# A change to a kernel

A Trainium2 kernel in raw Bass. Each change is traced through the code before it is run; then its result is given, and at the end why.

## The inputs

From the reference program:

~~~python
kernel_name = 'mk_adj_preln_d2_adj_r2_a67b18'
~~~

The reference program's inputs, by name, type and shape:

~~~text
x: float32 [4096, 128]
adj: float32 [4096, 4096]
L0_gnn_embed: float32 [128, 128]
L0_gnn_layer: float32 [256, 128]
L0_gnn_embed_bias: float32 [128]
L0_gnn_layer_bias: float32 [128]
L1_gnn_beta1: float32 [1]
L1_gnn_beta2: float32 [1]
~~~

## The kernel

This version passes the check below. Parts that the changes do not touch are left out, as marked.

~~~python
import numpy as np
import concourse.bass as bass
import concourse.mybir as mybir
from contextlib import ExitStack
def build(nc, x, adj, adj_t, embed, layer, embed_bias, layer_bias, beta1, beta2, out):
    f32, f16, i32 = mybir.dt.float32, mybir.dt.float16, mybir.dt.int32
    ACT, ALU, AX = mybir.ActivationFunctionType, mybir.AluOpType, mybir.AxisListType
    ts, ds = bass.ts, bass.ds
    N, F = x.shape
    P = 128
    NB = N // P
    CH = 512
    CB = CH // P
    NC = N // CH
    TB = 4
    NT = NB // TB
    SB = 2
    NS = NB // SB
    ER = 2
    LAG = 4
    AW = 2 * F + 1
    XP = 4
    EPS, MAX_TANH, LN_EPS, NORM_EPS, LEAK = 1e-7, 1.0 - 1e-6, 1e-5, 1e-12, 0.3
    TINY = 1e-30
    FS = 256.0
    P_LOG = 15 * float(np.log(2.0))
    BETA_MAX = 4.0
    SERIES = 0.25
    ctx = ExitStack()
    with ctx:
        def sb(name, shape, dt=f32):
            return ctx.enter_context(nc.sbuf_tensor(name, shape, dt))
        def sem(name):
            return ctx.enter_context(nc.semaphore(name))
# ... lines 35 to 38 left out
        p_rings = h_all[:, 0:LAG * SB * CH].bitcast(f16).rearrange("p (s r n) -> p s r n", s=2, r=LAG)
        ph_ring, pl_ring = p_rings[:, 0], p_rings[:, 1]
        set1 = sb("set1", [P, 2 * NB * F + NB])
        v_sb = set1[:, 0:NB * F].rearrange("p (b f) -> p b f", f=F)
# ... lines 43 to 50 left out
        e_ring = work[:, 0:ER * SB * CH].rearrange("p (r n) -> p r n", r=ER)
        m_ring = work[:, ER * SB * CH:(ER + LAG) * SB * CH].rearrange("p (r n) -> p r n", r=LAG)
        adj_rows = work[:, 0:N]
        scr_a = work[:, 0:NB * F].rearrange("p (b f) -> p b f", f=F)
# ... lines 55 to 70 left out
        beta_abs = sb("beta_abs", [P, 2])
        beta_big = sb("beta_big", [P, 2], i32)
        beta_scale = sb("beta_scale", [P, 2])
        beta_bias = sb("beta_bias", [P, 2])
# ... lines 75 to 91 left out
        s_ps = ctx.enter_context(nc.psum_tensor("s_ps", [P, 2, SB * CH], f32))
        acc_ps = ctx.enter_context(nc.psum_tensor("acc_ps", [P, CB, 512], f32))
# ... lines 94 to 100 left out
        w_last_ps = acc_ps[:, 3, :].rearrange("p (b f) -> p b f", f=F)
        xt_before_ps = acc_ps[:, 0, :]
        slot_ps = s_ps[:, 0, 0:CH]
        x_in = [sem(f"x_in{i}") for i in range(XP)]
        embed_in = sem("embed_in")
        weights_in = sem("weights_in")
        consts_made = sem("consts_made")
        tile_in = [sem(f"tile_in{k}") for k in range(NT)]
        agg_tiles = sem("agg_tiles")
        vec = sem("vec")
        asked = sem("asked")
        told = sem("told")
        flags = sem("flags")
        mean_made = sem("mean_made")
        xs_ready = sem("xs_ready")
        h_ready = sem("h_ready")
        web_made = sem("web_made")
        ht_done = sem("ht_done")
        ht_copied = sem("ht_copied")
        g_done = sem("g_done")
        gb_done = sem("gb_done")
        h1_done = sem("h1_done")
        g_copied = sem("g_copied")
        h1_copied = sem("h1_copied")
        v_ready = sem("v_ready")
        bias_part = sem("bias_part")
        at_ready = sem("at_ready")
        w_done = sem("w_done")
        w_read = sem("w_read")
        xn_ready = [sem(f"xn_ready{i}") for i in range(2)]
        xt_done = [sem(f"xt_done{i}") for i in range(2)]
        xt_hi = [sem(f"xt_hi{i}") for i in range(2)]
        xt_lo = [sem(f"xt_lo{i}") for i in range(2)]
        s_done = [sem(f"s_done{i}") for i in range(2)]
        exp_done = [sem(f"exp_done{i}") for i in range(2)]
        mask_done = [sem(f"mask_done{i}") for i in range(2)]
        ph_done = [sem(f"ph_done{i}") for i in range(2)]
        pl_done = [sem(f"pl_done{i}") for i in range(2)]
        pv_done = [sem(f"pv_done{i}") for i in range(2)]
        acc_out = [sem(f"acc_out{i}") for i in range(2)]
        sums_done = [sem(f"sums_done{i}") for i in range(2)]
        sums_out = [sem(f"sums_out{i}") for i in range(2)]
        clamped = [sem(f"clamped{i}") for i in range(2)]
        rows_in = [sem(f"rows_in{i}") for i in range(2)]
        rows_used = [sem(f"rows_used{i}") for i in range(2)]
        sm_done = [sem(f"sm_done{i}") for i in range(2)]
        sm_read = [sem(f"sm_read{i}") for i in range(2)]
        neg_done = [sem(f"neg_done{i}") for i in range(2)]
        neg_ready = [sem(f"neg_ready{i}") for i in range(2)]
        shift_ready = [sem(f"shift_ready{i}") for i in range(2)]
        max_step = [sem(f"max_step{i}") for i in range(2)]
        out_ready = sem("out_ready")
        stored = sem("stored")
        adj_tiles = adj_t.rearrange("(t b p) i -> t p b i", b=TB, p=P)
        x_v = x.rearrange("(b p) f -> p b f", p=P)
        out_v = out.rearrange("(b p) f -> p b f", p=P)
        adj_v = adj.rearrange("(b p) j -> b p j", p=P)
        def wait(eng, s, value):
            if not isinstance(value, int) or value > 0:
                eng.wait_ge(s, value)
        class Chain:
            def __init__(self, eng, s):
                self.eng, self.s, self.base, self.n = eng, s, 0, 0
            def __call__(self, ins):
                ins.then_inc(self.s, 1)
                self.n += 1
                self.eng.wait_ge(self.s, self.base + self.n)
        def over_f(ap):
            return ap.unsqueeze(2).to_broadcast([P, ap.shape[1], F])
        def over_b(ap, b):
            return ap.unsqueeze(1).to_broadcast([P, b, F])
        def c_last(c):
            return isinstance(c, int) and c == NC - 1
        PAUSES = 12
        LAST_SOURCES = (NC - 1) * CB // SB
        assert PAUSES < LAST_SOURCES
        ASKS_CHUNK = 6
        ASKS_ROWS = (3, 1)
        block = ctx.enter_context(nc.Block())
        @block.sync
        def _(sp):
            for i in range(XP):
                sp.dma_start(x_sb[:, ts(i, NB // XP), :], x_v[:, ts(i, NB // XP), :]).then_inc(x_in[i], 16)
            def load(k, c):
                sp.dma_start(ring[:, k, :, :], adj_tiles[k, :, :, ds(c * CH, CH)]).then_inc(tile_in[k], 16)
            for k in range(NT):
                load(k, 0)
            with sp.Fori(1, NC) as c:
                for k in range(NT):
                    sp.wait_ge(agg_tiles, (c - 1) * NT + (k + 1))
                    load(k, c)
            for la in range(2):
                for k in range(NT):
                    if la == 0:
                        sp.wait_ge(agg_tiles, (NC - 1) * NT + (k + 1))
                    else:
                        sp.wait_ge(mask_done[0], (NC - 1) * NS + 2 * k + 2)
                    load(k, 0)
                with sp.Fori(1, NC) as c:
                    for k in range(NT):
                        sp.wait_ge(mask_done[la], (c - 1) * NS + (2 * k + 2))
                        load(k, c)
        @block.gpsimd
        def _(pool):
            pool.memset(ident[:, :], 0.0).then_inc(consts_made, 1)
            pool.memset(ones[:, :], 1.0).then_inc(consts_made, 1)
            pool.memset(ones_h[:, :], 1.0).then_inc(consts_made, 1)
            pool.memset(p_log[:, :], P_LOG).then_inc(consts_made, 1)
            pool.wait_ge(consts_made, 4)
            pool.affine_select(out=ident[:, :], in_=ident[:, :], compare_op=ALU.not_equal, fill=1.0,
                               base=0, pattern=[[-1, P]], channel_multiplier=1).then_inc(consts_made, 1)
            pool.wait_ge(h1_done, NC)
            pool.memset(src[0][:, :, 2 * F:AW], FS).then_inc(consts_made, 1)
            pool.wait_ge(xn_ready[0], NC)
            pool.wait_ge(agg_tiles, NC * NT)
            pool.memset(src[1][:, :, 2 * F:AW], FS).then_inc(consts_made, 1)
            pool.wait_ge(flags, 1)
            for la in range(2):
                with pool.If(pool.value_load(beta_big[0:1, la:la + 1]) != 0):
                    if la == 0:
                        pool.wait_ge(xt_lo[0], NC)
                    else:
                        pool.wait_ge(pl_done[0], NC * NS)
                        pool.wait_ge(ph_done[0], NC * NS)
                    pool.dma_start(adj_rows, adj_v[0, :, :]).then_inc(rows_in[la], 16)
                    with pool.Fori(1, NB) as b:
                        pool.wait_ge(rows_used[la], b)
                        pool.dma_start(adj_rows, adj_v[ds(b, 1), :, :].rearrange("o p j -> p (o j)"))\
                            .then_inc(rows_in[la], 16)
            with pool.Fori(0, NC) as c:
                pool.wait_ge(out_ready, c + 1)
                pool.dma_start(out_v[:, ds(c * CB, CB), :], x_sb[:, ds(c * CB, CB), :]).then_inc(stored, 16)
            pool.wait_ge(stored, 16 * NC)
        @block.tensor
        def _(pe):
            pe.wait_ge(consts_made, 5)
            pe.wait_ge(embed_in, 16 * 2)
            def h_transposes(r):
                pe.wait_ge(h_ready, r + 1)
                wait(pe, ht_copied, r - 1)
                for b in range(CB):
                    last = nc.tensor.transpose(ht_ps[r % 2][:, ts(b, P)], h_sb[:, r * CB + b, :], ident[:, :])
                last.then_inc(ht_done, 1)
            h_transposes(0)
            for r in range(NC):
                if r + 1 < NC:
                    h_transposes(r + 1)
                pe.wait_ge(ht_copied, r + 1)
                wait(pe, g_copied, r - 1)
                for b in range(CB):
                    last = nc.tensor.matmul(g_ps[r % 2][:, b, :], ht_sb[:, ts(r * CB + b, P)], w1[:, 0:F],
                                            start=True, stop=True)
                last.then_inc(g_done, 1)
            pe.wait_ge(web_made, 1)
            for b in range(NB):
                last = nc.tensor.matmul(gb_ps[:, b:b + 1], ht_sb[:, ts(b, P)], web[:, :], start=True, stop=True)
            last.then_inc(gb_done, 1)
            pe.wait_ge(weights_in, 16 * 5)
            pe.wait_ge(g_copied, NC)
            for r in range(NC):
                wait(pe, h1_copied, r - 3)
                for b in range(CB):
                    last = nc.tensor.matmul(h1_ps[r % 4][:, b, :], ht_sb[:, ts(r * CB + b, P)], w1[:, F:2 * F],
                                            start=True, stop=True)
                last.then_inc(h1_done, 1)
            def layer_product(w_ps):
                for b in range(CB):
                    nc.tensor.matmul(w_ps[:, b, :], at_sb[:, ts(b, P)], w2[:, :], start=True, stop=True)
                for b in range(CB):
                    last = nc.tensor.matmul(n_ps[:, b:b + 1], at_sq[:, ts(b, P)], ones[:, 0:1],
                                            start=True, stop=True)
                last.then_inc(w_done, 1)
            def transposes(la, out_ps):
                for b in range(CB):
                    last = nc.tensor.transpose(out_ps[:, ts(b, P)], t3[:, b, :], ident[:, :])
                last.then_inc(xt_done[la], 1)
            def aggregate(c, parity, prev, prev2):
                agg = acc_ps[:, parity, :]
                for k in range(NT):
# ... lines 280 to 284 left out
                        if not prev:
                            pe.wait_ge(v_ready, jb + 1)
                        last = nc.tensor.matmul(agg, v_sb[:, jb, :], ring[:, k, b, :],
                                                start=jb == 0, stop=jb == NB - 1)
                    last.then_inc(agg_tiles, 1)
                    if prev and k == 0:
                        pe.wait_ge(at_ready, c)
                        wait(pe, w_read, c - 1)
                        layer_product(w_ps)
                    if prev2 and k == 3:
                        pe.wait_ge(xn_ready[0], c - 1)
                        transposes(0, xt_ps)
            aggregate(0, 0, False, False)
            aggregate(1, 1, True, False)
            with pe.Fori(1, NC // 2) as c2:
                aggregate(c2 * 2, 0, True, True)
                aggregate(c2 * 2 + 1, 1, True, True)
            def last_products():
                pe.wait_ge(at_ready, NC)
                layer_product(w_last_ps)
                pe.wait_ge(xn_ready[0], NC - 1)
                transposes(0, xt_before_ps)
            HI, LO = 0, 1
            PAIRS = ((HI, HI), (HI, LO), (LO, HI))
            def scores(la, c, t, shifted):
                slot_free = clamped[la] if shifted else exp_done[la]
                wait(pe, slot_free, c * NS + (t - 1))
                if shifted and t == 0:
                    pe.wait_ge(shift_ready[la], c + 1)
                for u in range(SB):
                    o = s_ps[:, t % 2, ts(u, CH)]
                    for a, b in PAIRS:
                        last = nc.tensor.matmul(o, xt[la][:, a, ts(t * SB + u, P)], xt[la][:, b, ds(c * CH, CH)],
                                                start=(a, b) == (HI, HI), stop=(a, b) == PAIRS[-1] and not shifted)
                    if shifted:
                        last = nc.tensor.matmul(o, ones[0:NB, :], neg_rows[:, :, :].rearrange("b c p -> b (c p)"),
                                                start=False, stop=True)
                last.then_inc(s_done[la], 1)
            def weighted_sum(la, c, t):
                pe.wait_ge(pl_done[la], c * NS + (t + 1))
                if t == 0:
                    wait(pe, acc_out[la], c)
                for u in range(SB):
                    jb = t * SB + u
                    for b in range(CB):
                        col = ts(u * CB + b, P)
                        nc.tensor.matmul(acc_ps[:, b, 0:AW], ph_ring[:, t % LAG, col], src[la][:, jb, :],
                                         start=jb == 0, stop=False)
                        last = nc.tensor.matmul(acc_ps[:, b, F:AW], pl_ring[:, t % LAG, col],
                                                src[la][:, jb, F:AW], start=False, stop=jb == NB - 1)
                last.then_inc(pv_done[la], 1)
            def row_maxima(la):
                def block_row(b):
                    for j in range(NC):
                        wait(pe, sm_read[la], b * NC + j)
                        for n, (p, q) in enumerate(PAIRS):
                            last = nc.tensor.matmul(s_ps[:, 0, 0:CH], xt[la][:, p, ds(b * P, P)],
                                                    xt[la][:, q, ts(j, CH)], start=n == 0, stop=n == 2)
                        last.then_inc(sm_done[la], 1)
                block_row(0)
                with pe.Fori(1, NB) as b:
                    block_row(b)
                pe.wait_ge(neg_ready[la], 1)
                nc.tensor.transpose(s_ps[0:NB, 1, 0:P], ext[:, :], ident[:, :]).then_inc(neg_done[la], 1)
                pe.wait_ge(neg_ready[la], 2)
            def chunk(la, c, first, shifted):
                joined = la == 0 and first and not shifted
                for t in range(NS):
                    if joined and t == 1:
                        last_products()
                    if joined and t == LAG:
                        pe.wait_ge(w_read, NC)
                        pe.wait_ge(xt_lo[0], NC - 1)
                    if joined and t == LAST_SOURCES:
                        pe.wait_ge(exp_done[0], t - 1)
                        pe.wait_ge(xn_ready[0], NC)
                        transposes(0, slot_ps)
                    if t >= LAG:
                        weighted_sum(la, c, t - LAG)
                    elif t and not first:
                        weighted_sum(la, c - 1, NS - LAG + t)
                    if joined and t == LAST_SOURCES:
                        pe.wait_ge(xt_lo[0], NC)
                    scores(la, c, t, shifted)
                if la == 0 or first:
                    pe.wait_ge(clamped[la] if shifted else exp_done[la], c * NS + (NS - 1))
                if first:
                    for jb in range(NB):
                        last = nc.tensor.matmul(s_ps[:, 0, 0:AW], ones_h[:, :], src[la][:, jb, :],
                                                start=jb == 0, stop=jb == NB - 1)
                    last.then_inc(sums_done[la], 1)
                elif la == 0:
                    pe.wait_ge(xn_ready[1], c)
                    transposes(1, slot_ps)
                weighted_sum(la, c, NS - LAG)
                if first:
                    pe.wait_ge(sums_out[la], 1)
                elif la == 0:
                    pe.wait_ge(xt_lo[1], c)
            def attention(la, shifted):
                if la == 0 and shifted:
                    last_products()
                    pe.wait_ge(xn_ready[0], NC)
                    transposes(0, slot_ps)
                    pe.wait_ge(xt_lo[0], NC)
                if shifted:
                    row_maxima(la)
                chunk(la, 0, True, shifted)
                with pe.Fori(1, NC) as c:
                    chunk(la, c, False, shifted)
                for t in range(1, LAG):
                    weighted_sum(la, NC - 1, NS - LAG + t)
                if la == 0:
                    pe.wait_ge(xn_ready[1], NC)
                    transposes(1, slot_ps)
            pe.wait_ge(flags, 1)
            for la in range(2):
                if la == 0:
                    pe.wait_ge(w_read, NC - 1)
                    pe.wait_ge(xt_lo[0], NC - 2)
                else:
                    pe.wait_ge(xt_lo[1], NC)
                pe.wait_ge(consts_made, 6 + la)
                with pe.If(pe.value_load(beta_big[0:1, la:la + 1]) == 0):
                    attention(la, False)
                with pe.Else():
                    attention(la, True)
        @block.scalar
        def _(act):
            act.dma_start(w1[:, 0:F], embed).then_inc(embed_in, 16)
            act.dma_start(eb[:, :], embed_bias.rearrange("(a f) -> a f", a=1).to_broadcast([P, F]))\
                .then_inc(embed_in, 16)
            for dst, s in ((w1[:, F:2 * F], layer[0:F, :]), (w2[:, :], layer[F:2 * F, :]),
# ... lines 418 to 422 left out
            def on(func, dst, s, **kw):
                asks[1] += 1
                act.wait_ge(asked, asks[0] + asks[1])
                nc.scalar.activation(dst, s, func, **kw).then_inc(told, 1)
            def log_terms(z, plus, minus):
                on(ACT.Ln, plus, z, bias=1.0)
                on(ACT.Ln, minus, z, bias=1.0, scale=-1.0)
            def sm(i, w):
                return small[:, i, 0:w]
            def relu(r):
                act.wait_ge(xs_ready, r + 1)
                nc.scalar.activation(h_sb[:, ts(r, CB), :], scr_b[:, ts(r, CB), :], ACT.Relu).then_inc(h_ready, 1)
            def g_out(r):
                act.wait_ge(g_done, r + 1)
                for b in range(CB):
                    q = r * CB + b
                    nc.scalar.activation(h1_sb[:, q, :], g_ps[r % 2][:, b, :], ACT.Square,
                                         accum_out=small[:, 10, q:q + 1])
                nc.scalar.activation(scr_a[:, ts(r, CB), :], g_ps[r % 2], ACT.Copy).then_inc(g_copied, 1)
            def h1_out(r):
                act.wait_ge(h1_done, r + 1)
                if r == 0:
                    act.wait_ge(g_copied, NC)
                nc.scalar.activation(h1_sb[:, ts(r, CB), :], h1_ps[r % 4], ACT.Copy).then_inc(h1_copied, 1)
# ... lines 447 to 463 left out
            def split_columns(la, c, ps):
                act.wait_ge(xt_done[la], c + 1)
                nc.scalar.activation(xt[la][:, 0, ds(c * CH, CH)], ps, ACT.Copy).then_inc(xt_hi[la], 1)
            def gnn_chunk(c, parity, first, pause=None):
                pause = pause or (lambda i: None)
                act.wait_ge(agg_tiles, c * NT + NT)
                if first:
                    act.wait_ge(h1_copied, NC)
                else:
                    act.wait_ge(w_done, c)
                nc.scalar.activation(at_sq, acc_ps[:, parity, :], ACT.Square)
# ... lines 475 to 493 left out
            def turn(c, parity, first, pause=None):
                asks[0], asks[1] = c * ASKS_CHUNK + start, 0
                gnn_chunk(c, parity, first, pause)
                assert asks[1] == ASKS_CHUNK
            turn(0, 0, True)
            turn(1, 1, False)
            with act.Fori(1, NC // 2 - 1) as c2:
                turn(c2 * 2, 0, False)
                turn(c2 * 2 + 1, 1, False)
            turn(NC - 2, 0, False)
            asks_gnn = start + NC * ASKS_CHUNK
            def exps(la, c, t, shifted):
                if shifted:
                    act.wait_ge(clamped[la], c * NS + (t + 1))
                    nc.scalar.activation(e_ring[:, t % ER, :], e_ring[:, t % ER, :], ACT.Exp,
                                         bias=p_log[:, 0:1]).then_inc(exp_done[la], 1)
                    return
                act.wait_ge(s_done[la], c * NS + (t + 1))
                wait(act, mask_done[la], c * NS + (t + 1 - ER))
                nc.scalar.activation(e_ring[:, t % ER, :], s_ps[:, t % 2, :], ACT.Exp,
                                     bias=beta_bias[:, la:la + 1], scale=beta_scale[:, la:la + 1])\
                    .then_inc(exp_done[la], 1)
            def p_hi(la, c, t):
                act.wait_ge(mask_done[la], c * NS + (t + 1))
                wait(act, pv_done[la], c * NS + (t + 1 - LAG))
                nc.scalar.activation(ph_ring[:, t % LAG, :], m_ring[:, t % LAG, :], ACT.Copy)\
                    .then_inc(ph_done[la], 1)
            def sums_leave(la, c):
                act.wait_ge(pv_done[la], c * NS + NS)
                nc.scalar.activation(accs[:, :, :], acc_ps[:, :, 0:AW], ACT.Copy).then_inc(acc_out[la], 1)
            def ask_of(la, c, n):
                act.wait_ge(asked, c * ASKS_ROWS[la] + (asks_la[la] + n + 1))
            def averages(la, c):
                ask_of(la, c, 0)
                for b in range(CB):
                    last = nc.scalar.activation(t1[:, b, :], t2[:, b, :], ACT.Copy, scale=small[:, 0, b:b + 1])
                last.then_inc(told, 1)
            def squares(c):
                ask_of(0, c, 1)
                for b in range(CB):
                    last = nc.scalar.activation(t2[:, b, :], t1[:, b, :], ACT.Square,
                                                accum_out=small[:, 2, b:b + 1])
                last.then_inc(told, 1)
            def rows_hi(c):
                nc.scalar.activation(src[1][:, ds(c * CB, CB), F:2 * F], t1[:, :, :], ACT.Copy, scale=FS)\
                    .then_inc(told, 1)
            def normalised(c):
                ask_of(0, c, 2)
                for b in range(CB):
                    last = nc.scalar.activation(t3[:, b, :], t1[:, b, :], ACT.Copy, scale=small[:, 1, b:b + 1])
                last.then_inc(xn_ready[1], 1)
            def chunk(la, c, first, shifted, t0=0):
                for t in range(t0, NS):
                    if la == 0 and first and not shifted and t == LAST_SOURCES:
                        split_columns(0, NC - 1, slot_ps)
# ... lines 549 to 568 left out
            def between(i):
                exps(0, 0, i + 1, False)
                if i >= 0:
                    p_hi(0, 0, i)
            def attention(la, shifted):
                if la == 0 and shifted:
                    turn(NC - 1, 1, False)
                    split_columns(0, NC - 1, slot_ps)
                if la == 0 and not shifted:
                    turn(NC - 1, 1, False, between)
                    chunk(0, 0, True, False, PAUSES + 1)
                else:
                    chunk(la, 0, True, shifted)
                with act.Fori(1, NC) as c:
                    chunk(la, c, False, shifted)
                p_hi(la, NC - 1, NS - 1)
                sums_leave(la, NC - 1)
                averages(la, NC - 1)
                if la == 0:
                    squares(NC - 1)
                    rows_hi(NC - 1)
                    normalised(NC - 1)
                    split_columns(1, NC - 1, slot_ps)
            asks_la = [asks_gnn, asks_gnn + NC * ASKS_ROWS[0]]
            act.wait_ge(flags, 1)
            for la in range(2):
                with act.If(act.value_load(beta_big[0:1, la:la + 1]) == 0):
                    attention(la, False)
                with act.Else():
                    attention(la, True)
        @block.vector
        def _(dve):
            step = Chain(dve, vec)
            answers, asks = [0, 0], [0]
            V = nc.vector
            def ask(ins, n=1):
                ins.then_inc(asked, n)
                asks[0] += n
                dve.wait_ge(asked, answers[0] + asks[0])
            def answered(n=1):
                answers[1] += n
                dve.wait_ge(told, answers[0] + answers[1])
            def sm(i, w):
                return small[:, i, 0:w]
            def total(dst, s):
                step(V.tensor_reduce(dst, s, axis=AX.X, op=ALU.add))
            def inv_sqrt(y, v, t):
                step(V.tensor_scalar(y.bitcast(i32), v.bitcast(i32), 1, None, ALU.logical_shift_right))
                step(V.tensor_scalar(y.bitcast(i32), y.bitcast(i32), -1.0, float(0x5F3759DF), ALU.mult, ALU.add))
                for _ in range(3):
                    step(V.tensor_tensor(t, y, y, ALU.mult))
                    step(V.scalar_tensor_tensor(t, t, -0.5, v, ALU.mult, ALU.mult))
                    step(V.scalar_tensor_tensor(y, t, 1.5, y, ALU.add, ALU.mult))
            def norm(n, rn, squares, eps, w):
                v, t = sm(14, w), sm(15, w)
                step(V.tensor_scalar(v, squares, TINY, None, ALU.max))
                inv_sqrt(rn, v, t)
                V.tensor_tensor(n, rn, v, ALU.mult)
                step(V.tensor_scalar(rn, rn, 1.0 / eps, None, ALU.min))
                step(V.tensor_scalar(n, n, eps, None, ALU.max))
            def atanh_over(c, n, rn, w):
# ... lines 630 to 636 left out
                answered(2)
                step(V.tensor_tensor(lp, lp, lm, ALU.subtract))
                step(V.scalar_tensor_tensor(s, lp, -0.5, s, ALU.mult, ALU.add))
                step(V.tensor_scalar(u, z, SERIES, None, ALU.is_lt))
# ... lines 641 to 662 left out
            def blocks(r):
                return range(r * CB, (r + 1) * CB)
# ... lines 665 to 675 left out
            for r in range(NC):
                for b in blocks(r):
                    ins = V.tensor_scalar(scr_b[:, b, :], x_sb[:, b, :], mean_var[:, b, 0:1], small[:, 1, b:b + 1],
                                          ALU.subtract, ALU.mult)
                ins.then_inc(xs_ready, 1)
            dve.wait_ge(xs_ready, NC)
# ... lines 682 to 725 left out
            step(V.tensor_scalar(beta_nsign[:, :], beta_sign[:, :], -1.0, None, ALU.mult))
            V.tensor_scalar(beta_big[:, :], beta_abs[:, :], BETA_MAX, None, ALU.is_gt).then_inc(flags, 1)
            assert asks[0] == answers[1]
            start = answers[1]
            steps_start = step.n
            def split_columns(la, c, ps):
                dve.wait_ge(xt_hi[la], c + 1)
                V.tensor_tensor(xt[la][:, 1, ds(c * CH, CH)], ps, xt[la][:, 0, ds(c * CH, CH)], ALU.subtract)\
                    .then_inc(xt_lo[la], 1)
            def gnn_chunk(c, first, pause=None):
                pause = pause or (lambda i: None)
                w_in = w_last_ps if c_last(c) else w_ps
                rows = ds(c * CB, CB)
                both, squares = slice(CB, 2 * CB), small[:, 2, 0:2 * CB]
# ... lines 740 to 792 left out
                for b in range(CB):
                    ins = V.tensor_scalar(t2[:, b, :], t1[:, b, :], mean_var[:, b, 0:1], None, ALU.subtract)
                step(ins)
                pause(8)
                for b in range(CB):
                    ins = V.scalar_tensor_tensor(t3[:, b, :], t2[:, b, :], 0.0, t2[:, b, :], ALU.max, ALU.mult,
                                                 accum_out=small[:, 2, CB + b:CB + b + 1])
                step(ins)
                pause(9)
                step(V.tensor_scalar(squares, squares, TINY, None, ALU.max))
                inv_sqrt(sm(1, 2 * CB), squares, sm(3, 2 * CB))
                pause(10)
                for b in range(CB):
                    ins = V.tensor_scalar(t2[:, b, :], t2[:, b, :], 0.0, small[:, 1, b:b + 1], ALU.max, ALU.mult)
                ask(ins)
                V.tensor_tensor(sm(0, CB), small[:, 1, both], small[:, 2, both], ALU.mult)
                pause(11)
                answered(2)
                step(V.scalar_tensor_tensor(src[0][:, rows, 0:F], t2[:, :, :], FS, src[0][:, rows, F:2 * F],
                                            ALU.mult, ALU.subtract))
                step(V.tensor_tensor(sm(0, CB), sm(0, CB), sm(1, CB), ALU.mult))
                step(V.tensor_scalar(sm(0, CB), sm(0, CB), NORM_EPS, None, ALU.max))
                step(V.reciprocal(sm(1, CB), sm(0, CB)))
                for b in range(CB):
                    ins = V.tensor_scalar(t3[:, b, :], t2[:, b, :], small[:, 1, b:b + 1], FS, ALU.mult, ALU.mult)
                ins.then_inc(xn_ready[0], 1)
            STEPS = 80
            def gnn_turn(c, first, pause=None):
                step.base, step.n = c * STEPS + steps_start, 0
                answers[0], answers[1], asks[0] = c * ASKS_CHUNK + start, 0, 0
                gnn_chunk(c, first, pause)
                assert step.n == STEPS and answers[1] == ASKS_CHUNK, (step.n, answers[1])
            gnn_turn(0, True)
            with dve.Fori(1, NC - 1) as c:
                gnn_turn(c, False)
            steps_gnn = steps_start + NC * STEPS
            asks_gnn = start + NC * ASKS_CHUNK
            tile_base = [16 * NC * (1 + la) for la in range(2)]
            def clamp(la, c, t):
                dve.wait_ge(s_done[la], c * NS + (t + 1))
                wait(dve, mask_done[la], c * NS + (t + 1 - ER))
                V.tensor_scalar(e_ring[:, t % ER, :], s_ps[:, t % 2, :], beta_scale[:, la:la + 1], 0.0,
                                ALU.mult, ALU.min).then_inc(clamped[la], 1)
            def mask(la, c, t):
                k, half_tile = t * SB // TB, t * SB % TB
                dve.wait_ge(exp_done[la], c * NS + (t + 1))
                if half_tile == 0:
                    dve.wait_ge(tile_in[k], 16 * c + (tile_base[la] + 16))
                wait(dve, pl_done[la], c * NS + (t + 1 - LAG))
                V.scalar_tensor_tensor(m_ring[:, t % LAG, :], ring[:, k, half_tile:half_tile + SB, :]
                                       .rearrange("p b i -> p (b i)"), 0.0, e_ring[:, t % ER, :],
                                       ALU.is_gt, ALU.mult).then_inc(mask_done[la], 1)
            def p_lo(la, c, t):
                dve.wait_ge(ph_done[la], c * NS + (t + 1))
                wait(dve, pv_done[la], c * NS + (t + 1 - LAG))
                V.tensor_tensor(pl_ring[:, t % LAG, :], m_ring[:, t % LAG, :], ph_ring[:, t % LAG, :],
                                ALU.subtract).then_inc(pl_done[la], 1)
            def averages(la, c):
                step.base, step.n = c * ROWS[la] + steps_la[la], 0
                den = accs[:, :, 2 * F]
                dve.wait_ge(acc_out[la], c + 1)
                V.tensor_scalar(zero[:, :], den, 0.0, None, ALU.is_equal)
                step(V.tensor_scalar(sm(1, CB), den, TINY, None, ALU.max))
                step(V.reciprocal(sm(0, CB), sm(1, CB)))
                V.tensor_tensor(t2[:, :, :], accs[:, :, 0:F], accs[:, :, F:2 * F], ALU.add).then_inc(asked, 1)
            def leaky(la, c):
                dve.wait_ge(told, c * TOLD_ROWS[la] + (told_la[la] + 1))
                for b in range(CB):
                    ins = V.scalar_tensor_tensor(t1[:, b, :], mean_row[:, :], zero[:, b:b + 1], t1[:, b, :],
                                                 ALU.mult, ALU.add)
                step(ins)
                ins = V.scalar_tensor_tensor(t1[:, :, :], t1[:, :, :], LEAK, t1[:, :, :], ALU.mult, ALU.max)
                if la == 0:
                    ins.then_inc(asked, 1)
                else:
                    step(ins)
                    rows = ds(c * CB, CB)
                    V.tensor_tensor(x_sb[:, rows, :], x_sb[:, rows, :], t1[:, :, :], ALU.add).then_inc(out_ready, 1)
            def rows_lo(c):
                rows = ds(c * CB, CB)
                dve.wait_ge(told, c * TOLD_ROWS[0] + (told_la[0] + 3))
                V.scalar_tensor_tensor(src[1][:, rows, 0:F], t1[:, :, :], FS, src[1][:, rows, F:2 * F],
                                       ALU.mult, ALU.subtract)
            NORM_PARTS = 13
            def norm_part(la_c, i):
                v, y, w = sm(2, CB), sm(1, CB), sm(3, CB)
                if i == 0:
                    dve.wait_ge(told, la_c * TOLD_ROWS[0] + (told_la[0] + 2))
                else:
                    dve.wait_ge(vec, la_c * ROWS[0] + (steps_la[0] + ROWS[0] - NORM_PARTS + 1 + i))
                if i == 0:
                    ins = V.tensor_scalar(v, v, TINY, None, ALU.max)
                elif i == 1:
                    ins = V.tensor_scalar(y.bitcast(i32), v.bitcast(i32), 1, None, ALU.logical_shift_right)
                elif i == 2:
                    ins = V.tensor_scalar(y.bitcast(i32), y.bitcast(i32), -1.0, float(0x5F3759DF),
                                          ALU.mult, ALU.add)
                elif i == NORM_PARTS - 1:
                    V.tensor_scalar(y, y, 1.0 / NORM_EPS, FS, ALU.min, ALU.mult).then_inc(asked, 1)
                    return
                elif i % 3 == 0:
                    ins = V.tensor_tensor(w, y, y, ALU.mult)
                elif i % 3 == 1:
                    ins = V.scalar_tensor_tensor(w, w, -0.5, v, ALU.mult, ALU.mult)
                else:
                    ins = V.scalar_tensor_tensor(y, w, 1.5, y, ALU.add, ALU.mult)
                ins.then_inc(vec, 1)
                step.n += 1
            ROWS = (3 + NORM_PARTS - 1, 4)
            TOLD_ROWS = (3, 1)
            steps_la = [steps_gnn, steps_gnn + NC * ROWS[0]]
            told_la = [asks_gnn, asks_gnn + NC * TOLD_ROWS[0]]
            def chunk(la, c, first, shifted, t0=0):
                for t in range(t0, NS):
                    between = la == 0 and not first
                    if la == 0 and first and not shifted and t == LAST_SOURCES:
                        split_columns(0, NC - 1, slot_ps)
                    if between and t == NS - 1:
                        split_columns(1, c - 1, slot_ps)
                    if shifted:
                        if t == 0 and not first:
                            shift_rows(la, c)
                        clamp(la, c, t)
                    mask(la, c, t)
                    if between and LAG + 3 <= t <= LAG + 8:
                        norm_part(c - 1, 2 * (t - LAG - 3))
                    if t:
                        p_lo(la, c, t - 1)
                    elif not first:
                        p_lo(la, c - 1, NS - 1)
                    if not first and t == LAG - 1:
                        averages(la, c - 1)
                    if not first and t == LAG + 1:
                        leaky(la, c - 1)
                    if between and LAG + 3 <= t <= LAG + 8:
                        norm_part(c - 1, 2 * (t - LAG - 3) + 1)
                    if between and t == LAG + 8:
                        norm_part(c - 1, NORM_PARTS - 1)
                    if between and t == LAG + 9:
                        rows_lo(c - 1)
                if first:
                    dve.wait_ge(sums_out[la], 1)
                    V.tensor_tensor(mean_row[:, :], fallback[:, 0:F], fallback[:, F:2 * F], ALU.add)\
                        .then_inc(mean_made, 1)
                    dve.wait_ge(mean_made, la + 1)
                    V.tensor_scalar(mean_row[:, :], mean_row[:, :], 1.0 / (N * FS), None, ALU.mult)
                else:
                    assert step.n == ROWS[la], step.n
            def shift_rows(la, c):
                wait(dve, s_done[la], c * NS)
                V.tensor_tensor(neg_rows[:, :, :], neg_t[:, :].unsqueeze(1).to_broadcast([NB, CB, P]),
                                ident[0:NB, ds(c * CB, CB)].unsqueeze(2).to_broadcast([NB, CB, P]),
                                ALU.mult).then_inc(shift_ready[la], 1)
            def row_maxima(la):
                with dve.Fori(0, NB) as b:
                    dve.wait_ge(rows_in[la], b * 16 + 16)
                    for j in range(NC):
                        V.tensor_scalar(t1[:, :, :].rearrange("p b f -> p (b f)"), adj_rows[:, ts(j, CH)],
                                        0.0, -1e9, ALU.is_le, ALU.mult).then_inc(max_step[la], 1)
                        dve.wait_ge(max_step[la], b * (2 * NC) + (2 * j + 1))
                        dve.wait_ge(sm_done[la], b * NC + (j + 1))
                        V.scalar_tensor_tensor(t2[:, :, :].rearrange("p b f -> p (b f)"), s_ps[:, 0, 0:CH],
                                               beta_sign[:, la:la + 1], t1[:, :, :].rearrange("p b f -> p (b f)"),
                                               ALU.mult, ALU.add).then_inc(max_step[la], 1)
                        dve.wait_ge(max_step[la], b * (2 * NC) + (2 * j + 2))
                        V.tensor_reduce(ext8[:, j:j + 1], t2[:, :, :].rearrange("p b f -> p (b f)"),
                                        axis=AX.X, op=ALU.max).then_inc(sm_read[la], 1)
                    dve.wait_ge(sm_read[la], b * NC + NC)
                    V.tensor_reduce(ext[:, ds(b, 1)], ext8[:, :], axis=AX.X, op=ALU.max).then_inc(rows_used[la], 1)
                dve.wait_ge(rows_used[la], NB)
                V.tensor_scalar(ext[:, :], ext[:, :], -2.0 * FS ** 2, beta_nsign[:, la:la + 1],
                                ALU.max, ALU.mult).then_inc(neg_ready[la], 1)
                dve.wait_ge(neg_done[la], 1)
                V.tensor_copy(neg_t[:, :], s_ps[0:NB, 1, 0:P]).then_inc(neg_ready[la], 1)
                dve.wait_ge(neg_ready[la], 2)
            def between(i):
                mask(0, 0, i)
                if i:
                    p_lo(0, 0, i - 1)
            def attention(la, shifted):
                if la == 0 and shifted:
                    gnn_turn(NC - 1, False)
                    split_columns(0, NC - 1, slot_ps)
                if shifted:
                    row_maxima(la)
                    shift_rows(la, 0)
                if la == 0 and not shifted:
                    gnn_turn(NC - 1, False, between)
                    chunk(0, 0, True, False, PAUSES)
                else:
                    chunk(la, 0, True, shifted)
                with dve.Fori(1, NC) as c:
                    chunk(la, c, False, shifted)
                p_lo(la, NC - 1, NS - 1)
                averages(la, NC - 1)
                leaky(la, NC - 1)
                if la == 0:
                    for i in range(NORM_PARTS):
                        norm_part(NC - 1, i)
                    rows_lo(NC - 1)
                    split_columns(1, NC - 1, slot_ps)
            dve.wait_ge(flags, 1)
            for la in range(2):
                with dve.If(dve.value_load(beta_big[0:1, la:la + 1]) == 0):
                    attention(la, False)
                with dve.Else():
                    attention(la, True)
def kernel(x, adj, L0_gnn_embed, L0_gnn_layer, L0_gnn_embed_bias, L0_gnn_layer_bias, L1_gnn_beta1, L1_gnn_beta2):
    import concourse.bacc as bacc
    from concourse.bass_utils import run_bass_kernel_spmd
    arrays = {"x": x, "adj": adj, "adj_t": np.asarray(adj).T, "embed": L0_gnn_embed, "layer": L0_gnn_layer,
              "embed_bias": L0_gnn_embed_bias, "layer_bias": L0_gnn_layer_bias,
              "beta1": L1_gnn_beta1, "beta2": L1_gnn_beta2}
    arrays = {f"in_{k}": np.ascontiguousarray(a) for k, a in arrays.items()}
    nc = bacc.Bacc("TRN2", target_bir_lowering=False, num_devices=1)
    args = [nc.dram_tensor(k, a.shape, mybir.dt.float32, kind="ExternalInput").ap() for k, a in arrays.items()]
    out = nc.dram_tensor("out_0", arrays["in_x"].shape, mybir.dt.float32, kind="ExternalOutput").ap()
    build(nc, *args, out)
    return run_bass_kernel_spmd(nc, [arrays], core_ids=[0]).results[0]["out_0"]
~~~

## The check

Each version is built for the chip and then run in the instruction-level simulator with its race detector on. The run must end, and the outputs must be finite and agree with the reference within bounds. A version can fail by a data race, a semaphore race, a deadlock, NaN or inf, wrong values, a read of memory that it has not written, or a refusal by the build. The simulator fills memory that was never written with NaN and refuses most reads of bytes that still belong to an earlier tile.

## Change 1, to the kernel above

~~~diff
--- before.py
+++ after.py
@@ -136,6 +136,7 @@
         mask_done = [sem(f"mask_done{i}") for i in range(2)]
         ph_done = [sem(f"ph_done{i}") for i in range(2)]
         pl_done = [sem(f"pl_done{i}") for i in range(2)]
+        pl_early = sem("pl_early")
         pv_done = [sem(f"pv_done{i}") for i in range(2)]
         acc_out = [sem(f"acc_out{i}") for i in range(2)]
         sums_done = [sem(f"sums_done{i}") for i in range(2)]
@@ -165,6 +166,11 @@
                 ins.then_inc(self.s, 1)
                 self.n += 1
                 self.eng.wait_ge(self.s, self.base + self.n)
+        def wait_p_lo(eng, la, n, joined):
+            if joined and n <= PAUSES:
+                wait(eng, pl_early, n)
+            else:
+                wait(eng, pl_done[la], n)
         def over_f(ap):
             return ap.unsqueeze(2).to_broadcast([P, ap.shape[1], F])
         def over_b(ap, b):
@@ -211,10 +217,16 @@
                                base=0, pattern=[[-1, P]], channel_multiplier=1).then_inc(consts_made, 1)
             pool.wait_ge(h1_done, NC)
             pool.memset(src[0][:, :, 2 * F:AW], FS).then_inc(consts_made, 1)
+            pool.wait_ge(flags, 1)
+            with pool.If(pool.value_load(beta_big[0:1, 0:1]) == 0):
+                for t in range(PAUSES):
+                    pool.wait_ge(ph_done[0], t + 1)
+                    wait(pool, pv_done[0], t + 1 - LAG)
+                    pool.tensor_tensor(pl_ring[:, t % LAG, :], m_ring[:, t % LAG, :], ph_ring[:, t % LAG, :],
+                                       ALU.subtract).then_inc(pl_early, 1)
             pool.wait_ge(xn_ready[0], NC)
             pool.wait_ge(agg_tiles, NC * NT)
             pool.memset(src[1][:, :, 2 * F:AW], FS).then_inc(consts_made, 1)
-            pool.wait_ge(flags, 1)
             for la in range(2):
                 with pool.If(pool.value_load(beta_big[0:1, la:la + 1]) != 0):
                     if la == 0:
@@ -320,8 +332,8 @@
                         last = nc.tensor.matmul(o, ones[0:NB, :], neg_rows[:, :, :].rearrange("b c p -> b (c p)"),
                                                 start=False, stop=True)
                 last.then_inc(s_done[la], 1)
-            def weighted_sum(la, c, t):
-                pe.wait_ge(pl_done[la], c * NS + (t + 1))
+            def weighted_sum(la, c, t, joined=False):
+                wait_p_lo(pe, la, c * NS + (t + 1), joined)
                 if t == 0:
                     wait(pe, acc_out[la], c)
                 for u in range(SB):
@@ -360,7 +372,7 @@
                         pe.wait_ge(xn_ready[0], NC)
                         transposes(0, slot_ps)
                     if t >= LAG:
-                        weighted_sum(la, c, t - LAG)
+                        weighted_sum(la, c, t - LAG, joined)
                     elif t and not first:
                         weighted_sum(la, c - 1, NS - LAG + t)
                     if joined and t == LAST_SOURCES:
@@ -376,7 +388,7 @@
                 elif la == 0:
                     pe.wait_ge(xn_ready[1], c)
                     transposes(1, slot_ps)
-                weighted_sum(la, c, NS - LAG)
+                weighted_sum(la, c, NS - LAG, joined)
                 if first:
                     pe.wait_ge(sums_out[la], 1)
                 elif la == 0:
@@ -833,20 +845,20 @@
                 wait(dve, mask_done[la], c * NS + (t + 1 - ER))
                 V.tensor_scalar(e_ring[:, t % ER, :], s_ps[:, t % 2, :], beta_scale[:, la:la + 1], 0.0,
                                 ALU.mult, ALU.min).then_inc(clamped[la], 1)
-            def mask(la, c, t):
+            def mask(la, c, t, joined=False):
                 k, half_tile = t * SB // TB, t * SB % TB
                 dve.wait_ge(exp_done[la], c * NS + (t + 1))
                 if half_tile == 0:
                     dve.wait_ge(tile_in[k], 16 * c + (tile_base[la] + 16))
-                wait(dve, pl_done[la], c * NS + (t + 1 - LAG))
+                wait_p_lo(dve, la, c * NS + (t + 1 - LAG), joined)
                 V.scalar_tensor_tensor(m_ring[:, t % LAG, :], ring[:, k, half_tile:half_tile + SB, :]
                                        .rearrange("p b i -> p (b i)"), 0.0, e_ring[:, t % ER, :],
                                        ALU.is_gt, ALU.mult).then_inc(mask_done[la], 1)
-            def p_lo(la, c, t):
+            def p_lo(la, c, t, n=1):
                 dve.wait_ge(ph_done[la], c * NS + (t + 1))
                 wait(dve, pv_done[la], c * NS + (t + 1 - LAG))
                 V.tensor_tensor(pl_ring[:, t % LAG, :], m_ring[:, t % LAG, :], ph_ring[:, t % LAG, :],
-                                ALU.subtract).then_inc(pl_done[la], 1)
+                                ALU.subtract).then_inc(pl_done[la], n)
             def averages(la, c):
                 step.base, step.n = c * ROWS[la] + steps_la[la], 0
                 den = accs[:, :, 2 * F]
@@ -913,11 +925,11 @@
                         if t == 0 and not first:
                             shift_rows(la, c)
                         clamp(la, c, t)
-                    mask(la, c, t)
+                    mask(la, c, t, t0 > 0)
                     if between and LAG + 3 <= t <= LAG + 8:
                         norm_part(c - 1, 2 * (t - LAG - 3))
-                    if t:
-                        p_lo(la, c, t - 1)
+                    if t > t0:
+                        p_lo(la, c, t - 1, 1 + t0 if t == t0 + 1 else 1)
                     elif not first:
                         p_lo(la, c - 1, NS - 1)
                     if not first and t == LAG - 1:
@@ -966,9 +978,7 @@
                 V.tensor_copy(neg_t[:, :], s_ps[0:NB, 1, 0:P]).then_inc(neg_ready[la], 1)
                 dve.wait_ge(neg_ready[la], 2)
             def between(i):
-                mask(0, 0, i)
-                if i:
-                    p_lo(0, 0, i - 1)
+                mask(0, 0, i, True)
             def attention(la, shifted):
                 if la == 0 and shifted:
                     gnn_turn(NC - 1, False)
~~~

### Trace

1. Hunks in order.
 - New semaphore `pl_early`.
 - New helper `wait_p_lo`: `pl_early` where `joined and n <= PAUSES`, else `pl_done[la]`.
 - gpsimd: `pool.wait_ge(flags, 1)` moves above the `src[1]` memset; a new `If` on `beta_big[0:1, 0:1]` holds 12 subtracts `m_ring - ph_ring -> pl_ring`, each incrementing `pl_early`.
 - PE: `weighted_sum` gains `joined`, passed at two calls in `chunk`.
 - DVE: `mask` gains `joined`; `p_lo` gains an increment `n`; `chunk` uses `t > t0` and a jump of `1 + t0`; `between` loses its `p_lo`.

2. Sizes. The kernel sets LAG=4, SB=2, CH=512, CB=4. `w_last_ps` splits 512 columns into CB blocks of F, so F=128. `PAUSES < LAST_SOURCES` with LAST_SOURCES=(NC-1)*2 needs NC at least 8; NC=8 fits `ext8` and the asserts, giving NB=32, NS=16, LAST_SOURCES=14. The counts below need only NS=16.

3. Who makes each low part in the joined first chunk? Pool makes t=0..11. DVE's `between(i)` for i=0..11 now runs `mask` only. `chunk(0, 0, True, False, PAUSES)` has t0=12: at t=12, `t > t0` is false and `first` holds, so nothing is made; at t=13, `p_lo(12)` with n=13; t=14 makes 13, t=15 makes 14; chunk c=1 at t=0 makes 15. All 16 are covered once.

4. Does `pl_done[0]` keep its count? It stands at 0 until `p_lo(12)` adds 13, giving 13 = 12+1. Then 14, 15, 16 follow. Waits in c=1: `mask` t=0 asks 16+1-4=13, which means the DVE read of `m_ring` slot 0 at t=12 is complete. Final value is NC*NS=128, as the pool's `pl_done[0], NC * NS` wait needs. An increment above 1 on a compute instruction already occurs through `ask(ins, n)`. In the shifted branch t0=0, so at t=1 the increment is `1 + 0` = 1; counts there are unchanged.

5. PE waits. `weighted_sum(0,0,0)` at t=4 waits `pl_early` 1; t=15 runs `weighted_sum(11)` with `pl_early` 12; the later `weighted_sum(la, c, NS - LAG, joined)` has n=13, so `pl_done[0]` 13, which is `p_lo(12)`. Sums 13..15 run in c=1 with `joined` false, waiting 14..16. When c is a register, `joined and n <= PAUSES` short-circuits before any comparison. Each wait names the semaphore its producer increments.

6. Does the pool read finished data? For t it waits `ph_done[0] >= t+1`. ACT's `p_hi(t)` waits `mask_done >= t+1`, so `m_ring` slot t%4 is written by then and `ph_ring` too. At t=0 no unwritten byte is read.

7. Could the pool overwrite `pl_ring` under PE? It waits `pv_done[0]` t-3: t=4 needs 1, t=11 needs 8. PE reads of t-4 are finished by then, since the Trainium skill (TensorE page) says matmuls complete in program order and the increment is on the last one. That slot is free.

8. Could `m_ring` be overwritten while the pool reads? `mask(t)` waits `pl_early >= t-3`: t=4 needs 1, t=12 needs 9, t=15 needs 12, and the largest n is 12, so `pl_early` serves every joined mask. `pl_early` also follows `ph_done`, which closes ACT's read of the same slot. For `ph_ring`, `p_hi(t)` waits `pv_done` t-3; PE had waited `pl_early` t-3 before that sum, so the pool's read is complete. Slot handover from pool to DVE: `p_lo(12)` writes slot 0, last written by pool t=8, behind `pv_done >= 9`. `p_lo(15)` needs 12. No pair is left open.

9. Eight Q7 cores: the GPSIMD page warns that a Pool instruction may read stale bytes that another core wrote in the preceding Pool instruction. The subtract is elementwise on the same partitions and its inputs come from ACT and DVE. Completion, and so the increment, waits for all eight cores. The hazard is absent.

10. Operands: all three are SBUF views; no PSUM, which GpSimd cannot access. Output fp16, inputs fp32 and fp16, as the DVE instruction had. Free size is 1024 on each. `ALU.subtract` elementwise is ordinary work.

11. `pl_ring` lies in `h_all`; are earlier readers of those bytes finished? The pool waited `h1_done` NC, after all PE transposes of `h_sb`, and `ph_done` follows ACT and DVE work up to the mask. The other views of `h_all` are in left-out lines; the first write of this ring was previously reached behind the same `ph_done`.

12. Does moving the `flags` wait, or the loop, stall something? `flags` comes from DVE's startup, before any `gnn_turn`. The PE wait `consts_made >= 6` for la=0 is met by the `src[0]` memset, still ahead of the loop. The `src[1]` memset (count 7) comes later, but its first consumer waits 7 before la=1. Its own waits are kept, so a later write there has no unguarded reader. The rows branch follows as before, and the value of `beta_big` is ready at both loads.

13. Is there a cycle? Pool t needs `ph_done` t+1 and `pv_done` t-3. ACT at `between(i)` needs mask i and `pv_done` i-3. DVE mask i needs exp i and low part i-4. PE step t needs low part t-4, then scores t. At t=4 PE also needs `w_read` NC and `xt_lo` NC-1; DVE reaches those no later than before, because it now waits for low part i-4 where it formerly also waited `ph_done` i inside `p_lo(i-1)`. At t=14 PE waits `xn_ready[0]` NC, at the end of the turn; DVE mask 11 needs exp 11, from scores 11, before that point. Every dependency points to an earlier t. The exact pause positions, and part of ACT's `chunk`, are left out and not guessed at.

14. Step accounting: `p_lo` used neither `step` nor `ask`, so STEPS=80 and ASKS_CHUNK=6 are untouched by its removal. `wait_p_lo` refers to `PAUSES`, assigned before any call.

15. Weighing: no fault found. The riskiest new access is the pool's read of `m_ring` against DVE's `mask` four steps later, closed by `wait_p_lo(dve, la, c * NS + (t + 1 - LAG), joined)`. The jump to 13 matches the handover. The version should pass.

Verdict before the run: it passes the check (chance of passing: 88 in 100).

### Result

The version passed the check.

## Why change 1 passed

A near version failed with a semaphore race:

~~~text
SemaphoreRace: DVE (I-7620) increments semaphore 152:pl_done0 from 12 to 13 and is not ordered after PE (I-1160)'s wait for it >= 11, which can be met by Pool (I-366) (incremented it to 11) and also by this update: on hardware the wait may pass after either.
~~~

From that version to this one (the hunks that bear on the fault; 3 others are left out):

~~~diff
--- before.py
+++ after.py
@@ -166,4 +167,9 @@
                 self.n += 1
                 self.eng.wait_ge(self.s, self.base + self.n)
+        def wait_p_lo(eng, la, n, joined):
+            if joined and n <= PAUSES:
+                wait(eng, pl_early, n)
+            else:
+                wait(eng, pl_done[la], n)
         def over_f(ap):
             return ap.unsqueeze(2).to_broadcast([P, ap.shape[1], F])
@@ -218,5 +224,5 @@
                     wait(pool, pv_done[0], t + 1 - LAG)
                     pool.tensor_tensor(pl_ring[:, t % LAG, :], m_ring[:, t % LAG, :], ph_ring[:, t % LAG, :],
-                                       ALU.subtract).then_inc(pl_done[0], 1)
+                                       ALU.subtract).then_inc(pl_early, 1)
             pool.wait_ge(xn_ready[0], NC)
             pool.wait_ge(agg_tiles, NC * NT)
@@ -327,6 +333,6 @@
                                                 start=False, stop=True)
                 last.then_inc(s_done[la], 1)
-            def weighted_sum(la, c, t):
-                pe.wait_ge(pl_done[la], c * NS + (t + 1))
+            def weighted_sum(la, c, t, joined=False):
+                wait_p_lo(pe, la, c * NS + (t + 1), joined)
                 if t == 0:
                     wait(pe, acc_out[la], c)
@@ -367,5 +373,5 @@
                         transposes(0, slot_ps)
                     if t >= LAG:
-                        weighted_sum(la, c, t - LAG)
+                        weighted_sum(la, c, t - LAG, joined)
                     elif t and not first:
                         weighted_sum(la, c - 1, NS - LAG + t)
@@ -840,18 +846,18 @@
                 V.tensor_scalar(e_ring[:, t % ER, :], s_ps[:, t % 2, :], beta_scale[:, la:la + 1], 0.0,
                                 ALU.mult, ALU.min).then_inc(clamped[la], 1)
-            def mask(la, c, t):
+            def mask(la, c, t, joined=False):
                 k, half_tile = t * SB // TB, t * SB % TB
                 dve.wait_ge(exp_done[la], c * NS + (t + 1))
                 if half_tile == 0:
                     dve.wait_ge(tile_in[k], 16 * c + (tile_base[la] + 16))
-                wait(dve, pl_done[la], c * NS + (t + 1 - LAG))
+                wait_p_lo(dve, la, c * NS + (t + 1 - LAG), joined)
                 V.scalar_tensor_tensor(m_ring[:, t % LAG, :], ring[:, k, half_tile:half_tile + SB, :]
                                        .rearrange("p b i -> p (b i)"), 0.0, e_ring[:, t % ER, :],
                                        ALU.is_gt, ALU.mult).then_inc(mask_done[la], 1)
-            def p_lo(la, c, t):
+            def p_lo(la, c, t, n=1):
                 dve.wait_ge(ph_done[la], c * NS + (t + 1))
                 wait(dve, pv_done[la], c * NS + (t + 1 - LAG))
                 V.tensor_tensor(pl_ring[:, t % LAG, :], m_ring[:, t % LAG, :], ph_ring[:, t % LAG, :],
-                                ALU.subtract).then_inc(pl_done[la], 1)
+                                ALU.subtract).then_inc(pl_done[la], n)
             def averages(la, c):
                 step.base, step.n = c * ROWS[la] + steps_la[la], 0
@@ -920,9 +926,9 @@
                             shift_rows(la, c)
                         clamp(la, c, t)
-                    mask(la, c, t)
+                    mask(la, c, t, t0 > 0)
                     if between and LAG + 3 <= t <= LAG + 8:
                         norm_part(c - 1, 2 * (t - LAG - 3))
                     if t > t0:
-                        p_lo(la, c, t - 1)
+                        p_lo(la, c, t - 1, 1 + t0 if t == t0 + 1 else 1)
                     elif not first:
                         p_lo(la, c - 1, NS - 1)
~~~

The count of finished low parts was the weak place. In the near version Pool incremented `pl_done[0]` to 12 and DVE's `p_lo(12)` raised the same semaphore to 13, while PE waited on it for `>= 11`, likely in `weighted_sum` for t=10.

DVE runs `p_lo(12)` after `mask` at t=13. That mask's wait only shows ten Pool subtracts done, and the `ph_done` and `pv_done` waits in `p_lo` show no more. DVE's increment could therefore lift a count of 10 to 11 before Pool had written the slot for t=10. The rule, from the message: a wait must not be satisfiable by another increment that is ordered neither after the wait nor after the increments the wait counts.

The change gives each producer its own count. Pool does `.then_inc(pl_early, 1)`, and `if joined and n <= PAUSES:` sends waits 1 to 12 there. Only DVE now raises `pl_done[0]`. Its first increment is `1 + t0 if t == t0 + 1 else 1`, which is 13, so every later wait keeps its old number.

The jump vouches for no Pool work that matters: PE has waited `pl_early` 12 at t=15 and DVE's mask at t=15 has waited 12, both before either asks `pl_done[0]` for 13.

On a chip. No chip run of this version is shown, and a pass in the simulator leaves that open.

The trace in hindsight. The forecast was right. Steps 3 to 5 decide it: one producer for each low part, `pl_done[0]` that "stands at 0 until `p_lo(12)` adds 13", so Pool no longer raises it, and "Each wait names the semaphore its producer increments". Step 8 adds the masks' `pl_early` waits up to 12.

One sentence is false as worded: step 13's "Every dependency points to an earlier t", since by its own list mask i needs exp i, and Pool's t needs `ph_done` t+1, which is `p_hi` of the same t. The order within one t (scores, exp, mask, high part, low part) still leaves no cycle among these. Step 15 ranks the `m_ring` read as riskiest and passes over the shared count on which the near version failed.

Step 2 takes NC=8, though the assert only gives at least 8. Step 4's "An increment above 1 on a compute instruction already occurs" is unshown: the one printed call of `ask` uses the default 1. Steps 11 and 13 lean on left-out lines. The result settles, for the simulated run, the doubts about earlier readers of `h_all`, a cycle and the legality of the Pool operands.

To carry over. When part of a loop's work moves to another engine, check whether both engines increment the semaphore that consumers count on, and whether the second engine's first increment is ordered, for every wait it could help satisfy, after that wait or after the increments that wait counts.
